# A change to a kernel

A Trainium2 kernel in raw Bass for eight cores. Each change is traced through the code before it is run; then its result is given, and at the end why.

## The inputs

From the reference program:

~~~python
kernel_name = 'mk_sandwich_d1_jaxref_2048_d97cb2'
~~~

The reference program's inputs, by name, type and shape, before any split over the cores:

~~~text
L0_attn_x: float32 [2, 8192, 2048]
L0_attn_q_a_w: float32 [2048, 1536]
L0_attn_q_a_ln_w: float32 [1536]
L0_attn_q_b_w: float32 [1536, 3072]
L0_attn_kv_a_w: float32 [2048, 576]
L0_attn_kv_a_ln_w: float32 [512]
L0_attn_kv_b_w: float32 [512, 4096]
L0_attn_o_w: float32 [2048, 2048]
L0_ffn_SU_ug: float32 [2048]
L0_ffn_SU_dp: float32 [8192]
L0_ffn_Wscale_ug: float32 [16384]
L0_ffn_Wscale_dp: float32 [2048]
L0_ffn_W_up: float32 [8192, 2048]
L0_ffn_W_gate: float32 [8192, 2048]
L0_ffn_W_down: float32 [2048, 8192]
~~~

## The kernel

This version passes the check below. Parts that the changes do not touch are left out, as marked.

~~~python
import contextlib
import math
import numpy as np
import ml_dtypes
import concourse.bass as bass
import concourse.mybir as mybir
from concourse.bass_utils import run_bass_kernel_spmd
F32 = mybir.dt.float32
BF16 = mybir.dt.bfloat16
AF = mybir.ActivationFunctionType
ALU = mybir.AluOpType
AX = mybir.AxisListType
D = 2048
H = 16
QK = 192
VD = 128
# ... lines 17 to 27 left out
T = 8192
OWN = T // 4
NT = OWN // 128
NKT = T // 128
NCH = OWN // 512
# ... lines 33 to 37 left out
def build_program():
    nc = bass.Bass("TRN2", target_bir_lowering=False)
    def din(name, shape, dt):
        return nc.dram_tensor(name, shape, dt, kind="ExternalInput")
    x_own = din("x_own", [OWN, D], F32)
# ... lines 43 to 72 left out
    ospill = nc.dram_tensor("ospill", [H * VD, OWN], BF16)
    x2d = nc.dram_tensor("x2d", [OWN, D], F32)
    zd = nc.dram_tensor("zd", [INTER, OWN], BF16)
    wdp = nc.dram_tensor("wdp", [INTER, D], BF16)
    with contextlib.ExitStack() as ctx:
        def sbuf(name, shape, dt):
            return ctx.enter_context(nc.sbuf_tensor(name, shape, dt))
        def sem(name):
            return ctx.enter_context(nc.semaphore(name))
        AR1 = sbuf("AR1", [128, 24576], F32)
        AR2 = sbuf("AR2", [128, 24576], F32)
        def v32(ar, off, n):
            return ar[:, off:off + n]
        def vbf(ar, off, n):
            return ar.ap().bitcast(BF16)[:, 2 * off:2 * off + n]
        onesb = sbuf("onesb", [128, 128], BF16)
        identb = sbuf("identb", [128, 128], BF16)
# ... lines 90 to 95 stand in the diff
        upsc_cols = sbuf("upsc_cols", [128, 64], F32)
        wscg_cols = sbuf("wscg_cols", [128, 64], F32)
        m64 = sbuf("m64", [128, 128], BF16)
        bns8 = sbuf("bns8", [128, 192], F32)
        mv8 = sbuf("mv8", [128, 16], F32)
        rst8 = sbuf("rst8", [128, 16], F32)
        nmr8 = sbuf("nmr8", [128, 8], F32)
        wqc_sb = sbuf("wqc_sb", [128, 12], F32)
        wkvc_sb = sbuf("wkvc_sb", [128, 4], F32)
        suug_sb = sbuf("suug_sb", [128, 16], F32)
        bnst = sbuf("bnst", [128, 24], F32)
        mvt = sbuf("mvt", [128, 2], F32)
        rstdt = sbuf("rstdt", [128, 4], F32)
        sstat = sbuf("sstat", [128, 16], F32)
        fc = sbuf("fc", [128, 5], F32)
# ... lines 111 to 114 left out
        g1 = ctx.enter_context(nc.psum_tensor("g1", [128, 1024], F32))
        g2 = ctx.enter_context(nc.psum_tensor("g2", [128, 1024], F32))
        g34 = ctx.enter_context(nc.psum_tensor("g34", [128, 1024], F32))
        g5 = ctx.enter_context(nc.psum_tensor("g5", [128, 512], F32))
        g6 = ctx.enter_context(nc.psum_tensor("g6", [128, 512], F32))
        g3 = g34.ap()[:, 0:512]
        g4 = g34.ap()[:, 512:1024]
        psA = g34.ap().bitcast(BF16)[:, 0:1024]
        psB = g34.ap().bitcast(BF16)[:, 1024:2048]
# ... lines 124 to 126 left out
        def stage_end(e, n):
            e.drain().then_inc(s_stage, 1)
            e.wait_ge(s_stage, ENGINES * n)
        def transposes16(e, src, ident, done):
            for j in range(16):
                t = e.transpose((psA if j < 8 else psB)[:, (j % 8) * 128:(j % 8) * 128 + 128],
                                src[:, j * 128:(j + 1) * 128], ident[:, :])
            t.then_inc(done, 1)
        def bn_stats4(e, src, done):
            for j in range(4):
                e.bn_stats(out=bnst[:, j * 6:(j + 1) * 6], in_=src[:, j * 512:(j + 1) * 512])
            e.drain()
            e.bn_aggr(out=mvt[:, 0:2], in_=bnst[:, :]).then_inc(done, 1)
        def ln_rstd(e, done):
            e.activation(out=rstdt[:, 0:1], in_=mvt[:, 1:2], func=AF.Ln, bias=fc[:, 0:1])
            e.drain()
            e.activation(out=rstdt[:, 1:2], in_=rstdt[:, 0:1], func=AF.Exp,
                         scale=-0.5).then_inc(done, 1)
        def evict16(e, dst, done):
            e.copy(out=dst[:, 0:1024], in_=psA[:, :])
            e.drain()
            e.copy(out=dst[:, 1024:2048], in_=psB[:, :]).then_inc(done, 1)
# ... lines 149 to 151 left out
        def const_sp(e):
            for dst, src in ((onesb, ones_bf), (identb, ident_bf), (identf, ident_f32),
                             (h128f, h128), (wqc_sb, wq_cols), (wkvc_sb, wkv_cols),
                             (suug_sb, su_ug_cols), (m64, m64_in), (fc, fconst)):
                e.dma_start(out=dst[:, :], in_=src.ap()).then_inc(s_const, 16)
# ... lines 157 to 159 left out
        def const_dve(e):
            e.wait_ge(s_const, 16 * N_CONST)
            e.memset(onesf[:, :], 1.0)
            e.drain()
            e.tensor_tensor(out=upsc_cols[:, :], in0=upsc_cols[:, :], in1=colscr[:, 0:64],
                            op=ALU.mult)
# ... lines 166 to 171 stand in the diff
            e.drain()
        qaw_bf = vbf(AR1, 0, 16 * 1536)
        qan_own = vbf(AR1, 12288, 12 * OWN)
        qan3 = qan_own.rearrange("p (c t) -> p c t", c=12)
        qatmp = v32(AR2, 4096, 1536)
        ln1tm = vbf(AR2, 5632, 2048)
        ln1fm = vbf(AR2, 6656, 2048)
        sqscr = v32(AR2, 7680, 512)
# ... lines 180 to 188 left out
        def a_sp(e):
            for i in range(NT):
                if i >= 2:
                    e.wait_ge(a_ln, i - 1)
                e.dma_start(out=AR2[:, (i % 2) * 2048:(i % 2) * 2048 + 2048],
                            in_=x_own[i * 128:(i + 1) * 128, :]).then_inc(a_x[i % 2], 16)
        def a_dve(e):
            for i in range(NT):
                xt = AR2[:, (i % 2) * 2048:(i % 2) * 2048 + 2048]
# ... lines 198 to 200 left out
                e.tensor_scalar(out=ln1tm, in0=xt, scalar1=mvt[:, 0:1], scalar2=rstdt[:, 1:2],
                                op0=ALU.subtract, op1=ALU.mult).then_inc(a_ln, 1)
                e.wait_ge(a_tmp, i + 1)
                for k3 in range(3):
# ... lines 205 to 208 left out
                    e.drain()
                e.tensor_tensor(out=sstat[:, 3:4], in0=sstat[:, 0:1], in1=sstat[:, 1:2], op=ALU.add)
                e.drain()
                e.tensor_tensor(out=sstat[:, 4:5], in0=sstat[:, 3:4], in1=sstat[:, 2:3],
                                op=ALU.add).then_inc(a_ssq, 1)
                e.wait_ge(a_qrstd, i + 1)
                e.tensor_scalar(out=ln1tm[:, 0:1536], in0=qatmp, scalar1=rstdt[:, 2:3],
                                scalar2=None, op0=ALU.mult).then_inc(a_qan, 1)
        def a_act(e):
            e.wait_ge(s_const, 16 * N_CONST)
            for i in range(NT):
# ... lines 220 to 226 left out
                e.drain()
                e.copy(out=qatmp[:, 1024:1536], in_=ps4[:, :]).then_inc(a_tmp, 1)
                e.wait_ge(a_ssq, i + 1)
                e.activation(out=rstdt[:, 3:4], in_=sstat[:, 4:5], func=AF.Ln, scale=1.0 / QL,
                             bias=fc[:, 1:2])
                e.drain()
                e.activation(out=rstdt[:, 2:3], in_=rstdt[:, 3:4], func=AF.Exp, scale=-0.5,
                             bias=fc[:, 2:3]).then_inc(a_qrstd, 1)
# ... lines 235 to 237 left out
                e.drain()
                e.copy(out=qan3[:, 8:12, i * 128:(i + 1) * 128],
                       in_=psB[:, 0:512].rearrange("p (c t) -> p c t", c=4)).then_inc(a_qev, 1)
# ... lines 241 to 285 left out
        def b_sync(e):
# ... lines 287 to 304 left out
            e.wait_ge(b_sp, 32 * NCH)
        def b_pe(e):
            def tail(t):
                e.wait_ge(b_rope, t + 1)
                if t > 0:
                    e.wait_ge(b_tev, t)
                for h in range(16):
                    e.transpose(psTn[:, h * 128:(h + 1) * 128],
                                qtm[t % 2][:, h * 192:h * 192 + 128], identb[:, :])
                for p in range(8):
                    m = e.transpose(psTr[:, p * 128:(p + 1) * 128],
                                    qrt[t % 2][:, p * 128:(p + 1) * 128], identb[:, :])
                m.then_inc(b_tp, 1)
            e.wait_ge(b_fold, 1)
            for t in range(NT):
                for half in range(2):
                    if t > 0 or half > 0:
                        e.wait_ge(b_ev, 2 * t + half)
# ... lines 323 to 334 left out
            e.transpose(g5[0:16, 0:128], colscr[:, 64:80], identf[:, :]).then_inc(b_t1, 1)
            e.wait_ge(b_m2, 1)
            e.transpose(g6[0:1, 0:16], colscr[0:16, 80:81], identf[0:16, 0:16]).then_inc(b_t2, 1)
        def b_act(e):
            def tail(t):
                if t % 4 == 0 and t > 0:
                    e.wait_ge(b_sp, 32 * (t // 4))
                e.wait_ge(b_tp, t + 1)
                tau = t % 4
                e.copy(out=qstn.rearrange("p (h t) -> p h t", h=16)[:, :, tau * 128:(tau + 1) * 128],
                       in_=psTn[:, :].rearrange("p (h t) -> p h t", h=16))
                e.copy(out=qstr.rearrange("p (h t) -> p h t", h=8)[:, :, tau * 128:(tau + 1) * 128],
                       in_=psTr[:, 0:1024].rearrange("p (h t) -> p h t", h=8)).then_inc(b_tev, 1)
# ... lines 348 to 365 left out
        def b_dve(e):
# ... lines 367 to 372 left out
            for t in range(NT):
# ... lines 374 to 379 left out
                ct, st = [x.rearrange("p (h d) -> p h d", h=16) for x in cs_sl[t % 2]]
# ... lines 381 to 439 left out
        def dec_at(i, half):
            if i < 5:
                return []
            wd, part = (i - 5) // 4, (i - 5) % 4
# ... lines 444 to 449 left out
        def c_sp(e):
            def load(i):
                if i >= 3:
                    e.wait_ge(c_ln, i - 2)
                e.dma_start(out=xk[i % 3], in_=x_batch[i * 128:(i + 1) * 128, :]
                            ).then_inc(c_x[i % 3], 16)
# ... lines 456 to 467 left out
            for i in range(NKT + 5):
                if i + 2 < NKT:
                    load(i + 2)
                if i >= 6 and (i - 6) % 4 == 1:
                    wd = (i - 6) // 4
# ... lines 473 to 481 left out
            def stats(i):
                e.wait_ge(c_x[i % 3], 16 * (i // 3 + 1))
                for j in range(4):
                    e.bn_stats(out=bnst[:, j * 6:(j + 1) * 6], in_=xk[i % 3][:, j * 512:(j + 1) * 512])
                e.drain()
                e.bn_aggr(out=bns8[:, (i % 2) * 2:(i % 2) * 2 + 2], in_=bnst[:, :]).then_inc(c_bn, 1)
# ... lines 488 to 559 left out
        def c_act(e):
            def rstd(i):
# ... lines 562 to 567 left out
                e.activation(out=bns8[:, 8 + i % 2:9 + i % 2], in_=bns8[:, 10:11], func=AF.Exp,
                             scale=-0.5).then_inc(c_rstd, 1)
            def t_evict(i):
                if i >= 2:
                    e.wait_ge(c_mm, i - 1)
                e.wait_ge(c_tp, i + 1)
                e.copy(out=ln1fmK[i % 2][:, 0:1024], in_=psA[:, :])
                e.copy(out=ln1fmK[i % 2][:, 1024:2048], in_=psB[:, :]).then_inc(c_fm, 1)
            def dec_evict(wd, g):
# ... lines 577 to 586 left out
                else:
                    tau, hg = (g - 16) // 4, (g - 16) % 4
# ... lines 589 to 591 left out
            def lt_evict(i):
                e.wait_ge(c_ktp, i + 1)
                wd, tau = i // 4, i % 4
# ... lines 595 to 606 left out
            for i in range(NKT + 5):
# ... lines 608 to 615 left out
                if i < NKT:
                    e.wait_ge(c_ssq, i + 1)
                    e.activation(out=bns8[:, 11:12], in_=bns8[:, 4 + i % 2:5 + i % 2], func=AF.Ln,
                                 bias=fc[:, 1:2])
# ... lines 620 to 624 left out
                    e.activation(out=kvc_tm[i % 2], in_=psKA[:, :], func=AF.Copy,
                                 scale=bns8[:, 12:13]).then_inc(c_kvc, 1)
# ... lines 627 to 630 left out
        def c_pe(e):
            def tr(i):
                e.wait_ge(c_ln, i + 1)
                if i > 0:
                    e.wait_ge(c_fm, i)
                transposes16(e, ln1tmK[i % 2], identb, c_tp)
            def dec(wd, g):
# ... lines 638 to 643 left out
                for cc in range(4):
# ... lines 645 to 648 left out
                    else:
                        tau, hg = (g - 16) // 4, (g - 16) % 4
# ... lines 651 to 811 left out
        def d_act(e):
            def den(u):
                s = den_slot(u)
                e.wait_ge(d_sc, s + 1)
                e.activation(out=lnd, in_=psS[s % 3][:, 0:512], func=AF.Ln,
                             scale=2.0 ** DEN_LOG2).then_inc(d_exp, 1)
                e.drain()
                if u >= 2:
                    e.wait_ge(d_out, u - 1)
                e.activation(out=rec[u % 2], in_=lnd, func=AF.Exp, scale=-1.0,
                             bias=fc[:, 4:5]).then_inc(d_rec, 1)
            for u, (h, w) in enumerate(UNITS):
                for kg in range(KSTEPS[w]):
# ... lines 825 to 829 left out
                    e.activation(out=exp2[n % NX][:, :, c0:512], in_=psS2[s % 3][:, :, c0:512],
                                 func=AF.Exp, bias=nbias[:, h:h + 1]).then_inc(d_exp, 1)
# ... lines 832 to 834 left out
        def d_dve(e):
# ... lines 836 to 843 left out
            for u, (h, w) in enumerate(UNITS):
                acc, acc2 = dacc[u % 2], dacc2[u % 2]
                for kg in range(KSTEPS[w]):
# ... lines 847 to 849 left out
                    if kg >= 8 * w:
                        r = kg % 2
                        e.tensor_tensor(out=x[:, :, c0:c0 + 128], in0=x[:, :, c0:c0 + 128],
                                        in1=maskT[:, r * 256:(r + 1) * 256].rearrange(
                                            "p (s q) -> p s q", s=2), op=ALU.mult).then_inc(d_msk, 1)
                        e.drain()
                    if kg == 0:
                        e.tensor_copy(out=acc, in_=expS[n % NX]).then_inc(d_acc, 1)
                    else:
                        e.tensor_tensor(out=acc2[:, :, c0:512], in0=acc2[:, :, c0:512],
                                        in1=x[:, :, c0:512], op=ALU.add).then_inc(d_acc, 1)
                    e.drain()
# ... lines 862 to 865 left out
                e.tensor_tensor(out=dsum, in0=acc[:, 0:512], in1=acc[:, 512:1024], op=ALU.add)
                e.drain()
                e.tensor_copy(out=dhi[u % 2], in_=dsum)
                e.drain()
# ... lines 870 to 1081 stand in the diff
        psF = [g5, g6]
        h_w = [sem(f"h_w{s}") for s in range(4)]
        h_wd = [sem("h_wd0"), sem("h_wd1")]
        h_wsc = sem("h_wsc")
        h_gate, h_up, h_silu, h_mid = sem("h_gate"), sem("h_up"), sem("h_silu"), sem("h_mid")
# ... lines 1087 to 1089 left out
        def folds_at(f, w):
            if w > 1 or f == 0:
                return []
            if f == NF - 1:
                return [(f - 1 + w, q) for q in range(4)]
            return [(f - 1, 2 * w), (f - 1, 2 * w + 1)]
        def h_ring_load(e, f):
            for k in range(2):
                if f >= 2:
                    e.wait_ge(h_up, 4 * (f - 1))
                e.dma_start(out=ring[(2 * f + k) % 4][:, :], in_=wug[(2 * f + k) * 128:
# ... lines 1101 to 1106 stand in the diff
            for f in range(NF):
                if f >= 2:
                    h_ring_load(e, f)
                    e.wait_ge(h_f, 4 * (f - 1))
                e.dma_start(out=wdf[f % 2][:, :], in_=wdn[f * 128:(f + 1) * 128, :]
                            ).then_inc(h_wd[f % 2], 16)
        def h_pe(e):
            def had(n):
                e.wait_ge(h_mid, n + 1)
                if n >= 2:
                    e.wait_ge(h_yev, n - 1)
                e.matmul(psY[n % 2][:, :], h128b_sb[:, :], mid[n % 2][:, :], start=True, stop=True
                         ).then_inc(h_y, 1)
# ... lines 1120 to 1150 left out
        def h_act(e):
            def evict(n):
                f, w = n // NCH, n % NCH
                if w == 0 and f > ZRES:
                    e.wait_ge(h_zst[0], 16 * (f - ZRES))
                if w == 2 and f > 0:
                    e.wait_ge(h_zst[1], 16 * f)
                dst = zst[w // 2] if (w >= 2 or f >= ZRES) else zc[f]
# ... lines 1159 to 1161 left out
            for n in range(NF * NCH):
# ... lines 1163 to 1166 left out
                e.activation(out=sg[n % 2][:, :], in_=psG[n % 2], func=AF.Silu,
                             scale=wscg_cols[:, f:f + 1]).then_inc(h_silu, 1)
# ... lines 1169 to 1171 left out
        def h_dve(e):
            def fold_evict(f, q):
# ... lines 1174 to 1176 left out
                e.scalar_tensor_tensor(out=wdo[f % 2][:, q * 512:(q + 1) * 512],
                                       in0=psF[q % 2][:, :], scalar=math.sqrt(0.5),
                                       in1=wsc_bc[:, q * 512:(q + 1) * 512],
                                       op0=ALU.mult, op1=ALU.mult).then_inc(h_fev, 1)
            e.wait_ge(h_wsc, 16)
            for n in range(NF * NCH):
# ... lines 1183 to 1189 left out
                e.scalar_tensor_tensor(out=mid[n % 2][:, :], in0=psU[n % 2],
                                       scalar=upsc_cols[:, f:f + 1], in1=sg[n % 2][:, :],
                                       op0=ALU.mult, op1=ALU.mult).then_inc(h_mid, 1)
        def h_sp(e):
            e.dma_start(out=wsc_bc[:, :], in_=wsc_dp_bc.ap()).then_inc(h_wsc, 16)
            def fold_store(f):
                e.wait_ge(h_fev, 4 * f + 4)
                e.dma_start(out=wdp[f * 128:(f + 1) * 128, :], in_=wdo[f % 2][:, :]
                            ).then_inc(h_wst[f % 2], 16)
            for f in range(NF):
                if f > 0:
                    fold_store(f - 1)
                if f == NF - 1:
                    fold_store(f)
                if f >= ZRES:
                    e.wait_ge(h_yev, NCH * f + 2)
                    e.dma_start(out=zd[f * 128:(f + 1) * 128, 0:1024], in_=zst[0][:, :]
                                ).then_inc(h_zst[0], 16)
# ... lines 1208 to 1217 stand in the diff
        i_w = [sem(f"i_w{s}") for s in range(4)]
        NZ0 = (NF - ZRES) // 4
        i_z = [sem(f"i_z{s}") for s in range(4)]
        i_mm, i_acc, i_ev, i_bs = sem("i_mm"), sem("i_acc"), sem("i_ev"), sem("i_bs")
        i_bn, i_rstd, i_nmr, i_nrm, i_x3 = (sem("i_bn"), sem("i_rstd"), sem("i_nmr"), sem("i_nrm"),
# ... lines 1223 to 1232 left out
        def i_sp(e):
            for k in range(8 * NS):
                g, aq = k // NS, k % NS
                if k == 0:
                    e.wait_ge(h_up, 4 * (NF - 1))
                    e.wait_ge(h_wst[0], 16 * (NF // 2))
                    e.wait_ge(h_wst[1], 16 * (NF // 2))
                elif k == 2:
                    e.wait_ge(h_up, 4 * NF)
                elif k >= 4:
                    wait_slot_used(e, k - 4)
                e.dma_start(out=ring[k % 4].rearrange("p (a o) -> p a o", a=4),
                            in_=wdp.ap().rearrange("(b a) o -> b a o", a=64)[
                                :, aq * 4:(aq + 1) * 4, (g % 4) * 512:(g % 4 + 1) * 512]
                            ).then_inc(i_w[k % 4], 16)
        def i_pool(e):
            e.wait_ge(h_up, 4 * NF)
            e.wait_ge(h_zst[0], 16 * (NF - ZRES))
            for s in range(NZ0):
# ... lines 1252 to 1258 stand in the diff
            e.wait_ge(h_y, NF * NCH)
            e.wait_ge(h_zst[1], 16 * NF)
            e.dma_start(out=xt[0][:, :], in_=x2d[0:128, :]).then_inc(i_x2, 16)
            for s in range(NS):
# ... lines 1263 to 1269 stand in the diff
                                "(a p) t -> p a t", p=128)).then_inc(i_z[q % 4], 16)
            for t in range(8):
                e.wait_ge(i_x3, t + 1)
                e.dma_start(out=out[t * 128:(t + 1) * 128, :], in_=xt[1][:, :]).then_inc(i_out, 16)
                if t < 7:
                    e.dma_start(out=xt[0][:, :], in_=x2d[(t + 1) * 128:(t + 2) * 128, :]
                                ).then_inc(i_x2, 16)
            for t in range(8):
# ... lines 1278 to 1280 left out
                e.dma_start(out=xq[t][:, :], in_=x2d[(8 + t) * 128:(9 + t) * 128, :]
# ... lines 1282 to 1286 left out
            e.wait_ge(i_out, 16 * NT)
        def i_pe(e):
# ... lines 1289 to 1294 left out
            e.wait_ge(h_fev, 4 * NF)
            e.wait_ge(h_yev, 4 * NF)
# ... lines 1297 to 1320 left out
        def i_act(e):
            def tail(j):
                t = j % 8
                e.wait_ge(i_bn, j + 1)
                e.activation(out=rst8[:, t:t + 1], in_=mv8[:, 2 * t + 1:2 * t + 2], func=AF.Ln,
                             bias=fc[:, 0:1])
                e.drain()
                e.activation(out=rst8[:, 8 + t:9 + t], in_=rst8[:, t:t + 1], func=AF.Exp,
                             scale=-0.5).then_inc(i_rstd, 1)
                dst = xt[1] if j < 8 else xt[j % 2]
                e.wait_ge(i_nmr, j + 1)
                if 0 < j < 8:
                    e.wait_ge(i_out, 16 * j)
                elif j == 8:
                    e.wait_ge(i_x3, 8)
                elif j == 9:
                    e.wait_ge(i_out, 16 * 8)
                elif j > 9:
                    e.wait_ge(i_x3, j - 1)
                e.activation(out=dst[:, :], in_=stash[t][:, :], func=AF.Identity,
                             scale=rst8[:, 8 + t:9 + t], bias=nmr8[:, t:t + 1]).then_inc(i_nrm, 1)
            e.wait_ge(h_zst[1], 16 * NF)
# ... lines 1343 to 1352 left out
        def i_dve(e):
            def tail(j):
                t = j % 8
                e.bn_aggr(out=mv8[:, 2 * t:2 * t + 2], in_=bns8[:, t * 24:(t + 1) * 24]
                          ).then_inc(i_bn, 1)
                e.wait_ge(i_rstd, j + 1)
                e.scalar_tensor_tensor(out=nmr8[:, t:t + 1], in0=mv8[:, 2 * t:2 * t + 1], scalar=-1.0,
                                       in1=rst8[:, 8 + t:9 + t], op0=ALU.mult, op1=ALU.mult
                                       ).then_inc(i_nmr, 1)
                if j < 8:
                    e.wait_ge(i_x2, 16 * (j + 1))
                    dst, nrm, res = xt[1], xt[1], xt[0]
                else:
                    e.wait_ge(i_xq[t % 2], 16 * (t // 2 + 1))
                    dst, nrm, res = xq[t], xt[j % 2], xq[t]
                e.wait_ge(i_nrm, j + 1)
                e.tensor_tensor(out=dst[:, :], in0=nrm[:, :], in1=res[:, :], op=ALU.add
                                ).then_inc(i_x3, 1)
            for g in range(8):
# ... lines 1372 to 1375 left out
                if g % 4 == 3:
                    e.drain()
                    for t in range(8):
                        tail((g // 4) * 8 + t)
        with nc.Block() as block:
            @block.tensor
            def _(e):
                a_pe(e)
                stage_end(e, 1)
                b_pe(e)
                stage_end(e, 2)
                c_pe(e)
                stage_end(e, 3)
                d_pe(e)
# ... lines 1390 to 1397 stand in the diff
            def _(e):
                a_act(e)
                stage_end(e, 1)
                b_act(e)
                stage_end(e, 2)
                c_act(e)
                stage_end(e, 3)
                d_act(e)
# ... lines 1406 to 1413 stand in the diff
            def _(e):
                const_dve(e)
                a_dve(e)
                stage_end(e, 1)
                b_dve(e)
                stage_end(e, 2)
                c_dve(e)
                stage_end(e, 3)
                d_dve(e)
# ... lines 1423 to 1430 stand in the diff
            def _(e):
                a_pool(e)
                stage_end(e, 1)
                b_pool(e)
# ... lines 1435 to 1445 stand in the diff
            def _(e):
                const_sp(e)
                a_sp(e)
                stage_end(e, 1)
                b_sync(e)
                stage_end(e, 2)
                c_sp(e)
                stage_end(e, 3)
                d_sp(e)
# ... lines 1455 to 1462 stand in the diff
def _host_inputs(inputs):
    x = np.ascontiguousarray(np.asarray(inputs["L0_attn_x"], dtype=np.float32)
                             .reshape(2 * T, D))
    q_a_w = np.ascontiguousarray(inputs["L0_attn_q_a_w"], dtype=np.float32)
# ... lines 1467 to 1545 left out
~~~

## The check

Each version is built for the chip and then run in the instruction-level simulator with its race detector on. The run must end, and the outputs must be finite and agree with the reference within bounds. A version can fail by a data race, a semaphore race, a deadlock, NaN or inf, wrong values, a read of memory that it has not written, or a refusal by the build. The simulator fills memory that was never written with NaN and refuses most reads of bytes that still belong to an earlier tile.

## Change 1, to the kernel above

~~~diff
--- before.py
+++ after.py
@@ -90,6 +90,7 @@
         identf = sbuf("identf", [128, 128], F32)
         h128f = sbuf("h128f", [128, 128], F32)
         hsu_sb = sbuf("hsu_sb", [128, 16 * 128], BF16)
+        hsun_sb = sbuf("hsun_sb", [128, 12 * 128], BF16)
         h128b_sb = sbuf("h128b_sb", [128, 128], BF16)
         colscr = sbuf("colscr", [128, 256], F32)
         rowscr = sbuf("rowscr", [16, 512], F32)
@@ -166,6 +167,10 @@
             for c in range(16):
                 e.tensor_scalar(out=hsu_sb[:, c * 128:(c + 1) * 128], in0=h128f[:, :],
                                 scalar1=suug_sb[:, c:c + 1], scalar2=1.0 / math.sqrt(2048.0),
+                                op0=ALU.mult, op1=ALU.mult)
+            for c in range(4, 16):
+                e.tensor_scalar(out=hsun_sb[:, (c - 4) * 128:(c - 3) * 128], in0=h128f[:, :],
+                                scalar1=suug_sb[:, c:c + 1], scalar2=-1.0 / math.sqrt(2048.0),
                                 op0=ALU.mult, op1=ALU.mult)
             e.tensor_scalar(out=h128b_sb[:, :], in0=h128f[:, :], scalar1=0.125,
                             scalar2=None, op0=ALU.mult).then_inc(s_folded, 1)
@@ -870,212 +875,222 @@
                 e.tensor_tensor(out=dlo[u % 2], in0=dsum, in1=dhi[u % 2], op=ALU.subtract
                                 ).then_inc(d_hl, 1)
             finish(NU - 1)
-        NW2 = OWN // 256
-        oww = vbf(AR1, 0, 16 * 2048)
-        ohw = [vbf(AR1, 16384 + s * 2048, 16 * 256) for s in range(2)]
-        aofb = [v32(AR2, 12288, 4096), v32(AR2, 16384, 4096)]
-        atm2 = [v32(AR2, 4096, 2048), v32(AR1, 20480, 2048)]
-        lnout = v32(AR2, 6144, 2048)
-        x2t = [v32(AR2, 8192 + s * 2048, 2048) for s in range(2)]
+        oww = vbf(AR2, 5120, 16 * 2048)
+        h_sb = vbf(AR1, 0, 16 * OWN)
+        xres = [v32(AR1, 16384 + s * 2048, 2048) for s in range(2)]
+        aon = v32(AR1, 20480, 2048)
+        oT = [vbf(AR1, 22528 + s * 1024, 2048) for s in range(2)]
+        ln3fm = [vbf(AR2, s * 2048, 16 * 256) for s in range(2)]
+        ln3tm = vbf(AR2, 4096, 2048)
+        fA = [v32(AR2, 21504 + s * 256, 256) for s in range(2)]
+        fB = [v32(AR2, 22016 + s * 256, 256) for s in range(4)]
+        psE = [g1.ap()[:, 0:512], g1.ap()[:, 512:1024], g2.ap()[:, 0:512], g2.ap()[:, 512:1024]]
+        psT = psA
+        psH = [g4, g5.ap(), g6.ap()]
+        st1, mv1, rs1, nm1 = (bns8[:, 0:24], bns8[:, 24:26], bns8[:, 28:29], bns8[:, 30:31])
+        st2, mv2, rs2 = bns8[:, 32:56], bns8[:, 56:58], bns8[:, 60:61]
+        lt1, lt2 = bns8[:, 62:63], bns8[:, 63:64]
         e_ow = sem("e_ow")
         e_oh = [sem("e_oh0"), sem("e_oh1")]
         e_xb = [sem("e_xb0"), sem("e_xb1")]
-        e_mm, e_ev, e_tp, e_at = sem("e_mm"), sem("e_ev"), sem("e_tp"), sem("e_at")
-        e_bn, e_rstd, e_ln, e_x2 = sem("e_bn"), sem("e_rstd"), sem("e_ln"), sem("e_x2")
+        e_mm, e_bn, e_rstd, e_nrm, e_x2 = (sem("e_mm"), sem("e_bn"), sem("e_rstd"), sem("e_nrm"),
+                                           sem("e_x2"))
+        e_bn2, e_rstd2, e_ln, e_tp, e_tev = (sem("e_bn2"), sem("e_rstd2"), sem("e_ln"), sem("e_tp"),
+                                             sem("e_tev"))
+        e_hm, e_hev, e_hb, e_h = sem("e_hm"), sem("e_hev"), sem("e_hb"), sem("e_h")
         e_st = [sem("e_st0"), sem("e_st1")]
-        def psdc(dc):
-            if dc < 8:
-                return (g1, g2)[dc // 4], (dc % 4) * 256
-            return (g3, g4, g5, g6)[(dc - 8) // 2], ((dc - 8) % 2) * 256
-        def e_pool(e):
+        NWH = OWN // 256
+        def h_group(it, dc):
+            if dc not in (1, 2) or it < 3:
+                return None
+            wd, g = (it - 3) // 2, (it - 3) % 2 * 2 + dc - 1
+            return (wd, g) if wd < NWH else None
+        def e_pool_early(e):
             e.dma_start(out=oww.rearrange("p (c n) -> p c n", c=16),
                         in_=o_w.ap().rearrange("(c p) n -> p c n", p=128)).then_inc(e_ow, 16)
+        def e_pool(e):
+            for t in range(NT):
+                if t >= 2:
+                    e.wait_ge(e_mm, 4 * (t - 1))
+                e.dma_start(out=oT[t % 2].rearrange("p (hh t) -> p hh t", hh=16),
+                            in_=ospill[:, :].rearrange("(hh p) t -> p hh t", p=128)[
+                                :, :, t * 128:(t + 1) * 128]).then_inc(e_oh[t % 2], 16)
         def e_sp(e):
-            def load_heads(w):
-                if w >= 2:
-                    e.wait_ge(e_mm, w - 1)
-                e.dma_start(out=ohw[w % 2].rearrange("p (hh t) -> p hh t", hh=16),
-                            in_=ospill[:, :].rearrange("(hh p) t -> p hh t", p=128)[
-                                :, :, w * 256:(w + 1) * 256]).then_inc(e_oh[w % 2], 16)
-            def residual(w):
-                for tau in range(2):
-                    i = w * 2 + tau
-                    if i >= 1:
-                        e.wait_ge(e_x2, i)
-                    e.dma_start(out=AR2[:, (w % 2) * 2048:(w % 2) * 2048 + 2048],
-                                in_=x_own[i * 128:(i + 1) * 128, :]).then_inc(e_xb[w % 2], 16)
-                    e.wait_ge(e_x2, i + 1)
-                    e.dma_start(out=x2d[i * 128:(i + 1) * 128, :], in_=x2t[w % 2][:, :]
-                                ).then_inc(e_st[w % 2], 16)
-            load_heads(0)
-            for w in range(NW2):
-                if w + 1 < NW2:
-                    load_heads(w + 1)
-                if w > 0:
-                    residual(w - 1)
-            residual(NW2 - 1)
-            e.wait_ge(e_st[0], 16 * NW2)
-            e.wait_ge(e_st[1], 16 * NW2)
+            def load(t):
+                if t >= 2:
+                    e.wait_ge(e_st[t % 2], 16 * (t // 2))
+                    e.wait_ge(e_ln, t - 1)
+                e.dma_start(out=xres[t % 2], in_=x_own[t * 128:(t + 1) * 128, :]
+                            ).then_inc(e_xb[t % 2], 16)
+            load(0)
+            load(1)
+            for t in range(NT):
+                e.wait_ge(e_x2, t + 1)
+                e.dma_start(out=x2d[t * 128:(t + 1) * 128, :], in_=xres[t % 2]
+                            ).then_inc(e_st[t % 2], 16)
+                if t + 2 < NT:
+                    load(t + 2)
+            e.wait_ge(e_st[0], 16 * (NT // 2))
+            e.wait_ge(e_st[1], 16 * (NT // 2))
         def e_pe(e):
-            def tail(w):
-                for tau in range(2):
-                    i = 2 * w + tau
-                    if tau == 0:
-                        e.wait_ge(e_ev, min(w + 2, NW2))
-                    if i > 0:
-                        e.wait_ge(e_at, i)
-                    for dc in range(16):
-                        t = e.transpose((g1 if dc < 8 else g2)[:, (dc % 8) * 128:(dc % 8) * 128 + 128],
-                                        aofb[w % 2][:, dc * 256 + tau * 128:dc * 256 + (tau + 1) * 128],
-                                        identf[:, :])
-                    t.then_inc(e_tp, 1)
+            def tr(t, half):
+                e.wait_ge(e_ln, t + 1)
+                if 2 * t + half > 0:
+                    e.wait_ge(e_tev, 2 * t + half)
+                for j in range(8):
+                    m = e.transpose(psT[:, j * 128:(j + 1) * 128],
+                                    ln3tm[:, (half * 8 + j) * 128:(half * 8 + j + 1) * 128],
+                                    identb[:, :])
+                m.then_inc(e_tp, 1)
+            def had(wd, g):
+                if g == 0:
+                    e.wait_ge(e_tev, 4 * (wd + 1))
+                for i in range(4):
+                    n = (wd * 4 + g) * 4 + i
+                    if n >= 3 and (n - 3) % 2 == 1:
+                        e.wait_ge(e_hev, (n - 3) // 2 + 1)
+                    elif n >= 3:
+                        e.wait_ge(e_hb, (n - 3) // 2 + 1)
+                    for k in range(4):
+                        c = 4 * k + i
+                        minus = bin(g & k).count("1") % 2
+                        lhs = hsun_sb[:, (c - 4) * 128:(c - 3) * 128] if minus else \
+                            hsu_sb[:, c * 128:(c + 1) * 128]
+                        m = e.matmul(psH[n % 3][:, 0:256], lhs,
+                                     ln3fm[wd % 2][:, c * 256:(c + 1) * 256],
+                                     start=(k == 0), stop=(k == 3))
+                    m.then_inc(e_hm, 1)
             e.wait_ge(e_ow, 16)
-            for w in range(NW2):
-                if w > 0:
-                    e.wait_ge(e_ev, w)
-                if w > 1:
-                    e.wait_ge(e_at, 2 * (w - 1))
-                if w > 0:
-                    for _ in range(16):
-                        e.matmul(g1[:, 0:512], onesb[:, :], hsu_sb[:, 0:512], start=True, stop=True)
-                e.wait_ge(e_oh[w % 2], 16 * (w // 2 + 1))
-                for dc in range(16):
-                    pst, col = psdc(dc)
-                    for hh in range(16):
-                        m = e.matmul(pst[:, col:col + 256],
-                                     oww[:, hh * 2048 + dc * 128:hh * 2048 + (dc + 1) * 128],
-                                     ohw[w % 2][:, hh * 256:(hh + 1) * 256],
-                                     start=(hh == 0), stop=(hh == 15))
-                m.then_inc(e_mm, 1)
-                if w > 0:
-                    tail(w - 1)
-            tail(NW2 - 1)
+            for it in range(NT + 3):
+                for dc in range(4):
+                    if it < NT:
+                        if dc == 0:
+                            e.wait_ge(e_oh[it % 2], 16 * (it // 2 + 1))
+                        if it > 0:
+                            e.wait_ge(e_nrm, 4 * (it - 1) + dc + 1)
+                        for hh in range(16):
+                            m = e.matmul(psE[dc], oT[it % 2][:, hh * 128:(hh + 1) * 128],
+                                         oww[:, hh * 2048 + dc * 512:hh * 2048 + (dc + 1) * 512],
+                                         start=(hh == 0), stop=(hh == 15))
+                        m.then_inc(e_mm, 1)
+                    if dc == 0 and 2 <= it < NT + 2:
+                        tr(it - 2, 1)
+                    if h_group(it, dc):
+                        had(*h_group(it, dc))
+                    if dc == 3 and 1 <= it < NT + 1:
+                        tr(it - 1, 0)
         def e_act(e):
-            def tail(w):
-                for tau in range(2):
-                    i = 2 * w + tau
-                    e.wait_ge(e_tp, i + 1)
-                    if i >= 2:
-                        e.wait_ge(e_ln, i - 1)
-                    e.copy(out=atm2[tau][:, 0:1024], in_=g1[:, :])
+            def t_evict(t, half):
+                wd = t // 2
+                if t % 2 == 0 and half == 0 and wd >= 2:
+                    e.wait_ge(e_hm, 16 * (wd - 1))
+                e.wait_ge(e_tp, 2 * t + half + 1)
+                e.copy(out=ln3fm[wd % 2].rearrange("p (c t) -> p c t", c=16)[
+                           :, half * 8:(half + 1) * 8, (t % 2) * 128:(t % 2) * 128 + 128],
+                       in_=psT[:, :].rearrange("p (c t) -> p c t", c=8)).then_inc(e_tev, 1)
+            def h_evict(wd, g):
+                for p in range(2):
+                    j = (wd * 4 + g) * 2 + p
+                    if j >= 2:
+                        e.wait_ge(e_hb, j - 1)
+                    e.wait_ge(e_hm, 2 * j + 2)
+                    e.copy(out=fA[j % 2], in_=psH[(2 * j + 1) % 3][:, 0:256]).then_inc(e_hev, 1)
+            for it in range(NT + 3):
+                if 2 <= it < NT + 2:
+                    t_evict(it - 2, 1)
+                if 1 <= it < NT + 1:
+                    t = it - 1
+                    e.wait_ge(e_bn2, t + 1)
+                    e.activation(out=lt2, in_=mv2[:, 1:2], func=AF.Ln, bias=fc[:, 0:1])
                     e.drain()
-                    e.copy(out=atm2[tau][:, 1024:2048], in_=g2[:, :]).then_inc(e_at, 1)
-                    e.wait_ge(e_bn, i + 1)
-                    ln_rstd(e, e_rstd)
-            for w in range(NW2):
-                e.wait_ge(e_mm, w + 1)
-                a = aofb[w % 2]
-                e.copy(out=a[:, 0:1024], in_=g1[:, :])
-                e.copy(out=a[:, 1024:2048], in_=g2[:, :])
-                e.copy(out=a[:, 2048:2560], in_=g3[:, :])
-                e.copy(out=a[:, 2560:3072], in_=g4[:, :])
-                e.copy(out=a[:, 3072:3584], in_=g5[:, :])
+                    e.activation(out=rs2, in_=lt2, func=AF.Exp, scale=-0.5).then_inc(e_rstd2, 1)
+                if h_group(it, 1):
+                    h_evict(*h_group(it, 1))
+                if h_group(it, 2):
+                    h_evict(*h_group(it, 2))
+                if it < NT:
+                    e.wait_ge(e_bn, it + 1)
+                    e.activation(out=lt1, in_=mv1[:, 1:2], func=AF.Ln, bias=fc[:, 0:1])
+                    e.drain()
+                    e.activation(out=rs1, in_=lt1, func=AF.Exp, scale=-0.5).then_inc(e_rstd, 1)
+                    e.drain()
+                    if it > 0:
+                        e.wait_ge(e_x2, it)
+                    for dc in range(4):
+                        e.activation(out=aon[:, dc * 512:(dc + 1) * 512], in_=psE[dc], func=AF.Copy,
+                                     scale=rs1).then_inc(e_nrm, 1)
+                if 1 <= it < NT + 1:
+                    t_evict(it - 1, 0)
+        def e_dve(e):
+            def stats(t, dc):
+                e.wait_ge(e_mm, 4 * t + dc + 1)
+                e.bn_stats(out=st1[:, dc * 6:(dc + 1) * 6], in_=psE[dc])
+            def butterfly(wd, g):
+                for p in range(2):
+                    j = (wd * 4 + g) * 2 + p
+                    even = psH[(2 * j) % 3][:, 0:256]
+                    e.wait_ge(e_hev, j + 1)
+                    e.tensor_tensor(out=fB[2 * p], in0=even, in1=fA[j % 2], op=ALU.add)
+                    e.tensor_tensor(out=fB[2 * p + 1], in0=even, in1=fA[j % 2], op=ALU.subtract
+                                    ).then_inc(e_hb, 1)
                 e.drain()
-                e.copy(out=a[:, 3584:4096], in_=g6[:, :]).then_inc(e_ev, 1)
-                if w > 0:
-                    tail(w - 1)
-            tail(NW2 - 1)
-        def e_dve(e):
-            for i in range(NT):
-                w, tau = i // 2, i % 2
-                e.wait_ge(e_at, i + 1)
-                bn_stats4(e, atm2[tau], e_bn)
-                e.wait_ge(e_rstd, i + 1)
-                e.tensor_scalar(out=lnout[:, :], in0=atm2[tau][:, :], scalar1=mvt[:, 0:1],
-                                scalar2=rstdt[:, 1:2], op0=ALU.subtract, op1=ALU.mult
-                                ).then_inc(e_ln, 1)
+                for p in range(2):
+                    for s, op in ((0, ALU.add), (2, ALU.subtract)):
+                        c = 4 * g + p + s
+                        m = e.tensor_tensor(out=h_sb[:, c * OWN + wd * 256:c * OWN + (wd + 1) * 256],
+                                            in0=fB[p], in1=fB[p + 2], op=op)
+                m.then_inc(e_h, 1)
                 e.drain()
-                e.wait_ge(e_xb[w % 2], 16 * (2 * (w // 2) + tau + 1))
-                n = 2 * (w // 2) + tau
-                if n > 0:
-                    e.wait_ge(e_st[w % 2], 16 * n)
-                e.tensor_tensor(out=x2t[w % 2][:, :], in0=lnout[:, :],
-                                in1=AR2[:, (w % 2) * 2048:(w % 2) * 2048 + 2048],
-                                op=ALU.add).then_inc(e_x2, 1)
-        h_sb = vbf(AR2, 0, 16 * OWN)
-        fA = [v32(AR1, c * 512, 512) for c in range(16)]
-        fB = [v32(AR1, 8192 + c * 512, 512) for c in range(16)]
-        ln3fm = vbf(AR1, 16384, 16 * 512)
-        ln3v = ln3fm.rearrange("p (c t) -> p c t", c=16)
-        ln3tm = vbf(AR1, 20480, 2048)
-        xb3 = v32(AR1, 21504, 2048)
-        g_x, g_bn, g_rstd, g_ln = sem("g_x"), sem("g_bn"), sem("g_rstd"), sem("g_ln")
-        g_tp, g_fm, g_mm, g_ev, g_h = sem("g_tp"), sem("g_fm"), sem("g_mm"), sem("g_ev"), sem("g_h")
-        def g_sp(e):
-            for i in range(NT):
-                if i >= 1:
-                    e.wait_ge(g_ln, i)
-                e.dma_start(out=xb3[:, :], in_=x2d[i * 128:(i + 1) * 128, :]).then_inc(g_x, 16)
-        def g_dve(e):
-            for w in range(NCH):
-                for tau in range(4):
-                    i = w * 4 + tau
-                    e.wait_ge(g_x, 16 * (i + 1))
-                    bn_stats4(e, xb3, g_bn)
-                    e.wait_ge(g_rstd, i + 1)
-                    e.tensor_scalar(out=ln3tm[:, :], in0=xb3[:, :], scalar1=mvt[:, 0:1],
-                                    scalar2=rstdt[:, 1:2], op0=ALU.subtract, op1=ALU.mult
-                                    ).then_inc(g_ln, 1)
-                e.wait_ge(g_ev, 16 * (w + 1))
-                cur, nxt = fA, fB
-                for st in range(4):
-                    step = 1 << st
-                    for c in range(16):
-                        dst = nxt[c][:, :] if st < 3 else h_sb[:, c * OWN + w * 512:
-                                                               c * OWN + w * 512 + 512]
-                        t = e.tensor_tensor(out=dst, in0=cur[c & ~step][:, :], in1=cur[c | step][:, :],
-                                            op=ALU.subtract if c & step else ALU.add)
-                    if st == 3:
-                        t.then_inc(g_h, 1)
+            for it in range(NT + 3):
+                if it < NT:
+                    stats(it, 0)
+                if 1 <= it < NT + 1:
+                    t = it - 1
+                    e.wait_ge(e_rstd, t + 1)
+                    e.scalar_tensor_tensor(out=nm1, in0=mv1[:, 0:1], scalar=-1.0, in1=rs1,
+                                           op0=ALU.mult, op1=ALU.mult)
                     e.drain()
-                    cur, nxt = nxt, cur
-        def g_act(e):
-            for w in range(NCH):
-                for tau in range(4):
-                    i = w * 4 + tau
-                    e.wait_ge(g_bn, i + 1)
-                    ln_rstd(e, g_rstd)
-                    e.wait_ge(g_tp, i + 1)
-                    if w > 0:
-                        e.wait_ge(g_mm, 16 * w)
-                    e.copy(out=ln3v[:, 0:8, tau * 128:(tau + 1) * 128],
-                           in_=psA[:, :].rearrange("p (c t) -> p c t", c=8))
+                    e.wait_ge(e_nrm, 4 * t + 4)
+                    e.wait_ge(e_xb[t % 2], 16 * (t // 2 + 1))
+                    e.scalar_tensor_tensor(out=xres[t % 2], in0=aon, scalar=nm1, in1=xres[t % 2],
+                                           op0=ALU.add, op1=ALU.add).then_inc(e_x2, 1)
                     e.drain()
-                    e.copy(out=ln3v[:, 8:16, tau * 128:(tau + 1) * 128],
-                           in_=psB[:, :].rearrange("p (c t) -> p c t", c=8)).then_inc(g_fm, 1)
-                if w > 0:
-                    e.wait_ge(g_h, w)
-                for c in range(16):
-                    e.wait_ge(g_mm, 16 * w + c + 1)
-                    e.copy(out=fA[c][:, :], in_=(g5, g6)[c % 2][:, :]).then_inc(g_ev, 1)
-        def g_pe(e):
-            for w in range(NCH):
-                for tau in range(4):
-                    i = w * 4 + tau
-                    e.wait_ge(g_ln, i + 1)
-                    if i > 0:
-                        e.wait_ge(g_fm, i)
-                    transposes16(e, ln3tm, identb, g_tp)
-                e.wait_ge(g_fm, 4 * (w + 1))
-                for c in range(16):
-                    n = 16 * w + c
-                    if n >= 2:
-                        e.wait_ge(g_ev, n - 1)
-                    e.matmul((g5, g6)[c % 2][:, :], hsu_sb[:, c * 128:(c + 1) * 128],
-                             ln3fm[:, c * 512:(c + 1) * 512], start=True, stop=True
-                             ).then_inc(g_mm, 1)
+                    for j in range(4):
+                        e.bn_stats(out=st2[:, j * 6:(j + 1) * 6],
+                                   in_=xres[t % 2][:, j * 512:(j + 1) * 512])
+                    e.drain()
+                    e.bn_aggr(out=mv2, in_=st2).then_inc(e_bn2, 1)
+                if it < NT:
+                    stats(it, 1)
+                if 1 <= it < NT + 1:
+                    t = it - 1
+                    e.wait_ge(e_rstd2, t + 1)
+                    if t > 0:
+                        e.wait_ge(e_tp, 2 * t)
+                    e.tensor_scalar(out=ln3tm, in0=xres[t % 2], scalar1=mv2[:, 0:1], scalar2=rs2,
+                                    op0=ALU.subtract, op1=ALU.mult).then_inc(e_ln, 1)
+                if h_group(it, 1):
+                    butterfly(*h_group(it, 1))
+                if it < NT:
+                    stats(it, 2)
+                if h_group(it, 2):
+                    butterfly(*h_group(it, 2))
+                if it < NT:
+                    stats(it, 3)
+                    e.drain()
+                    e.bn_aggr(out=mv1, in_=st1).then_inc(e_bn, 1)
         NF = INTER // 128
         ZRES = 36
-        P0 = [vbf(AR1, a * 512, 1024) for a in range(ZRES)]
-        P1 = [vbf(AR2, a * 512, 1024) for a in range(NF - ZRES)]
+        P0 = [vbf(AR2, a * 512, 1024) for a in range(ZRES)]
+        P1 = [vbf(AR1, a * 512, 1024) for a in range(NF - ZRES)]
         zc = P0 + P1
-        wdf = [vbf(AR1, 18432 + s * 1024, 2048) for s in range(2)]
-        wdo = [vbf(AR1, 20480 + s * 1024, 2048) for s in range(2)]
-        wsc_bc = v32(AR1, 22528, 2048)
-        ring = [vbf(AR2, 16384 + s * 1024, 2048) for s in range(4)]
-        sg = [v32(AR2, 20480 + s * 512, 512) for s in range(2)]
-        mid = [vbf(AR2, 21504 + s * 256, 512) for s in range(2)]
-        zst = [vbf(AR2, 22016 + s * 512, 1024) for s in range(2)]
+        wdf = [vbf(AR2, 18432 + s * 1024, 2048) for s in range(2)]
+        wdo = [vbf(AR2, 20480 + s * 1024, 2048) for s in range(2)]
+        wsc_bc = v32(AR2, 22528, 2048)
+        ring = [vbf(AR1, 16384 + s * 1024, 2048) for s in range(4)]
+        sg = [v32(AR1, 20480 + s * 512, 512) for s in range(2)]
+        mid = [vbf(AR1, 21504 + s * 256, 512) for s in range(2)]
+        zst = [vbf(AR1, 22016 + s * 512, 1024) for s in range(2)]
         psU = [g1.ap()[:, 0:512], g2.ap()[:, 0:512]]
         psG = [g1.ap()[:, 512:1024], g2.ap()[:, 512:1024]]
         psY = [g3, g4]
@@ -1101,6 +1116,9 @@
                                                                    (2 * f + k + 1) * 128, :]
                             ).then_inc(h_w[(2 * f + k) % 4], 16)
         def h_pool_early(e):
+            e.wait_ge(e_ln, NT)
+            e.wait_ge(e_st[0], 16 * (NT // 2))
+            e.wait_ge(e_st[1], 16 * (NT // 2))
             h_ring_load(e, 0)
             h_ring_load(e, 1)
         def h_pool(e):
@@ -1208,10 +1226,10 @@
                 e.wait_ge(h_yev, NCH * f + 4)
                 e.dma_start(out=zd[f * 128:(f + 1) * 128, 1024:2048], in_=zst[1][:, :]
                             ).then_inc(h_zst[1], 16)
-        stash = ([vbf(AR1, 18432 + t * 1024, 2048) for t in range(6)]
-                 + [vbf(AR2, 14336 + t * 1024, 2048) for t in range(2)])
-        xt = [v32(AR2, 20480 + s * 2048, 2048) for s in range(2)]
-        xq = [v32(AR1, t * 2048, 2048) for t in range(8)]
+        stash = ([vbf(AR2, 18432 + t * 1024, 2048) for t in range(6)]
+                 + [vbf(AR1, 14336 + t * 1024, 2048) for t in range(2)])
+        xt = [v32(AR1, 20480 + s * 2048, 2048) for s in range(2)]
+        xq = [v32(AR2, t * 2048, 2048) for t in range(8)]
         psD = [g1.ap()[:, 0:512], g1.ap()[:, 512:1024], g2.ap()[:, 0:512], g2.ap()[:, 512:1024],
                g3, g4, g5.ap(), g6.ap()]
         NS = 16
@@ -1252,7 +1270,7 @@
                 a = ZRES + 4 * s
                 if s >= 4:
                     e.wait_ge(i_z[s % 4], 16 * (s // 4))
-                e.dma_start(out=AR2.ap().bitcast(BF16)[:, s * 4096:(s + 1) * 4096].rearrange(
+                e.dma_start(out=AR1.ap().bitcast(BF16)[:, s * 4096:(s + 1) * 4096].rearrange(
                                 "p (a t) -> p a t", t=1024),
                             in_=zd[a * 128:(a + 4) * 128, 0:1024].rearrange("(a p) t -> p a t", p=128)
                             ).then_inc(i_z[s % 4], 16)
@@ -1263,7 +1281,7 @@
                 q = NZ0 + s
                 wait_slot_used(e, 3 * NS + s)
                 e.wait_ge(i_z[q % 4], 16 * (q // 4))
-                ar, col = (AR1, s * 4 * 1024) if s * 4 < ZRES else (AR2, (s * 4 - ZRES) * 1024)
+                ar, col = (AR2, s * 4 * 1024) if s * 4 < ZRES else (AR1, (s * 4 - ZRES) * 1024)
                 e.dma_start(out=ar.ap().bitcast(BF16)[:, col:col + 4096].rearrange(
                                 "p (a t) -> p a t", t=1024),
                             in_=zd[s * 512:(s + 1) * 512, 1024:2048].rearrange(
@@ -1390,8 +1408,6 @@
                 stage_end(e, 4)
                 e_pe(e)
                 stage_end(e, 5)
-                g_pe(e)
-                stage_end(e, 6)
                 h_pe(e)
                 i_pe(e)
             @block.scalar
@@ -1406,8 +1422,6 @@
                 stage_end(e, 4)
                 e_act(e)
                 stage_end(e, 5)
-                g_act(e)
-                stage_end(e, 6)
                 h_act(e)
                 i_act(e)
             @block.vector
@@ -1423,8 +1437,6 @@
                 stage_end(e, 4)
                 e_dve(e)
                 stage_end(e, 5)
-                g_dve(e)
-                stage_end(e, 6)
                 h_dve(e)
                 i_dve(e)
             @block.gpsimd
@@ -1435,11 +1447,11 @@
                 stage_end(e, 2)
                 c_pool(e)
                 stage_end(e, 3)
+                e_pool_early(e)
                 stage_end(e, 4)
                 e_pool(e)
+                h_pool_early(e)
                 stage_end(e, 5)
-                h_pool_early(e)
-                stage_end(e, 6)
                 h_pool(e)
                 i_pool(e)
             @block.sync
@@ -1455,8 +1467,6 @@
                 stage_end(e, 4)
                 e_sp(e)
                 stage_end(e, 5)
-                g_sp(e)
-                stage_end(e, 6)
                 h_sp(e)
                 i_sp(e)
     return nc
~~~

### Trace

1. The diff, hunk by hunk.
   - SBUF: adds `hsun_sb` [128, 1536] bf16.
   - `const_dve`: fills it for c = 4..15 with scale -1/sqrt(2048).
   - Stages e and g become one stage e. It has new layouts in AR1/AR2, psE (g1, g2), psT (bank g3), psH (g4, g5, g6) and new `e_*` semaphores. `oww` is loaded by Pool between stage_end 3 and 4.
   - Stages h and i: AR1 and AR2 are exchanged in P0, P1, wdf, wdo, wsc_bc, ring, sg, mid, zst, stash, xt, xq and two DMA targets.
   - `h_pool_early`: gains three waits and moves before stage_end 5.
   - Blocks: the g calls and stage_end 6 go from all five engines.

2. Space. AR1 and AR2 take 196608 bytes. The printed small tensors, with `hsun_sb` at 3072, sum to 14060 bytes, giving 210668. The usable size is about 208 KiB, so about 2,200 bytes remain for the tensors of lines 111 to 114, which are left out. `nbias` and similar columns are small, so the printed lines give no refusal, but the margin is thin.

3. Layout of stage e in words.
   - AR1: h_sb 0–16384, xres 16384–20480, aon 20480–22528, oT 22528–24576.
   - AR2: ln3fm 0–4096, ln3tm 4096–5120, oww 5120–21504, fA 21504–22016, fB 22016–23040.
   - Nothing overlaps. The bank lists psE, psT and psH are disjoint too.

4. Does the early `oww` load hit memory stage d uses? It follows stage_end 3, so stage c is finished. The AR2 extents of stage d are in left-out lines. The exchange of AR1 and AR2 is consistent with a free span there, but no printed line proves it. PE reads after `e.wait_ge(e_ow, 16)`. This stays an open risk.

5. Head tiles. Pool's load t waits `e_mm` 4(t-1): t=2 waits 4, which is tile 0 finished; t=15 waits 56, tile 13. PE waits `e_oh[it % 2]` at 16*(it//2+1): 16, 16, 32, and last 128. Load t+2 is issued only after PE used tile t, so no two DMAs in flight share a semaphore.

6. psE. PE at it, dc waits `e_nrm` 4(it-1)+dc+1, the ACT read of that bank. DVE's `bn_stats` read precedes `e_bn`, which ACT awaits before any of the four copies, so both readers are done. `st1` rewritten by stats(it+1,0)? That waits `e_mm` 4(it+1)+1, which follows e_nrm, hence e_bn. Closed.

7. LayerNorm one. ACT drains between Ln and Exp and again before using rs1. `aon` is rewritten only after `e_x2` reaches it. DVE reads aon after `e_nrm` 4t+4, drains after nm1, and computes aon + nm1 + x with nm1 = -mean·rs1, equal to the removed subtract/multiply/add. ACT rewrites rs1 after the next `e_bn`, which comes behind nm1 in DVE order.

8. xres. load(t) for t≥2 waits store t-2 (`e_st[t % 2]` 16*(t//2)) and `e_ln` t-1. At t=2: 16 and 1. At t=15: 112 and 14. DVE waits `e_xb` 16*(t//2+1). The mv2/rs2 handshake runs through e_bn2 and e_rstd2, one tile at a time; DVE reads both before issuing the next aggregate.

9. Transposes. ln3tm for tile t waits `e_tp` 2t, both halves of t-1. tr(t,half) waits `e_tev` 2t+half. t_evict at even t, wd≥2, waits `e_hm` 16(wd-1): at t=4, 16, all of window 0. Could the order stall at it=3? PE runs dc0, then tr(1,1), which needs e_ln 2 (DVE, it=2) and e_tev 3 (ACT, end of it=2). ACT then evicts tr(1,1), giving e_tev 4, and had(0,0) at dc1 needs exactly 4. No cycle.

10. psH ring of three. n=3 reuses the bank of n=0, an even index read by DVE, and waits e_hb 1. n=4 waits e_hev 1 for n=1. n=5 waits e_hb 2 for n=2. Butterfly 0 needs e_hev 1, which needs e_hm 2: n=0 and 1 only, so n=3 is not circular. DVE reaches butterfly(0,0) after stats(3,1), and PE issued that dc1 matmul before `had`. stats(3,2) and the second butterfly match PE's dc2 order; stats(3,3) follows. At it=18 h_group gives window 7, groups 2 and 3, the last ones. fA[j%2] waits e_hb j-1, freeing j-2. Each bank has one reader kind per use, so there is no bank conflict.

11. Arithmetic of the transform. PE sums blocks 4k+i with sign popcount(g&k); minus needs k≥1, so c≥4 and the hsun index c-4 is in 0..11. DVE then forms i0+i1+i2+i3, i0-i1+i2-i3, i0+i1-i2-i3, i0-i1-i2+i3 into 4g+0..3. This is the natural 16-point transform of the removed four-step butterfly. A drain separates the fB writes from their reads, and another closes each group. The group (0,0) is a non-empty tuple, so it is true. `hsun_sb` is complete long before, by the stage barriers.

12. Operand legality. The butterfly has one PSUM input and one SBUF input, within the rule of the Trainium skill's "PSUM — Partial Sum Buffer" that a VectorE instruction takes at most one PSUM tensor input. Matmul outputs are 512 or 256 fp32, at most one bank. Each accumulation group has its bank to itself, so no start flag clears another group. Transposes fill aligned bf16 runs.

13. `h_pool_early`. The ring at AR1 16384–20480 is exactly xres. It waits e_ln 16 (the last DVE reads) and both e_st at 128 (all stores landed). No other engine reads xres. This closes the suspicion of overwriting live data. Pool finishes e_pool first, and none of these waits depends on Pool's stage_end 5.

14. Exchanged layout in h and i. h_sb is AR1 0–16384 and P0 AR2 0–18432; P1, stash, xt, xq and both zd DMA targets move together, so each old overlap relation is mirrored. sg over aon and wdf/wdo over oww are first written after stage_end 5. x2d is fully stored before that barrier. Removing g takes away only the reload of x2d; all five engines lose the same barrier, so the stage counts agree.

15. Weighing. The riskiest proven access is the early ring load over xres, closed by the waits on `e_ln` and `e_st`. The two items without a printed closing line are stage d's use of AR2 5120–21504 and the space left for lines 111–114. Nothing printed leads to a failure, so the forecast is that the version passes.

Verdict before the run: it passes the check (chance of passing: 82 in 100).

### Result

The version passed the check. It also gave the right result on a Trainium2 chip.

## Why change 1 passed

A near version deadlocked:

~~~text
DeadlockException: Deadlock detected!
simulate(): machine quiescent with 5 timeline(s) still parked — deadlock:
  Core 0: DVE waits for ACT, ACT waits for PE, PE waits for DVE.
  Core 0: DVE is stuck at I-55944 (EventSemaphore, just before kernel.py:1070): e_rstd2 (Sem187) is 2 and must be >= 3. ACT I-45742 (Activation, kernel.py:1008) would add 1, but comes 5 instructions after I-45737, where ACT is stuck; 13 more instructions would add to it.
[cut]
~~~

From that version to this one:

~~~diff
--- before.py
+++ after.py
@@ -999,6 +999,4 @@
                 if 2 <= it < NT + 2:
                     t_evict(it - 2, 1)
-                if h_group(it, 1):
-                    h_evict(*h_group(it, 1))
                 if 1 <= it < NT + 1:
                     t = it - 1
@@ -1007,4 +1005,6 @@
                     e.drain()
                     e.activation(out=rs2, in_=lt2, func=AF.Exp, scale=-0.5).then_inc(e_rstd2, 1)
+                if h_group(it, 1):
+                    h_evict(*h_group(it, 1))
                 if h_group(it, 2):
                     h_evict(*h_group(it, 2))
~~~

The easiest place to break is the order inside `e_act` once the Hadamard groups start at it = 3. ACT's second eviction, j = 1, waits `e.wait_ge(e_hm, 2 * j + 2)`, that is 4. The fourth `e_hm` comes from n = 3, which PE may start only after `e_hb` 1, and that increment is in DVE's `butterfly`. Before it in the same trip, DVE stands at `e.wait_ge(e_rstd2, t + 1)`, which is 3 for t = 2. So ACT must issue the `rs2` activation with `.then_inc(e_rstd2, 1)` before `h_evict(*h_group(it, 1))`. The code does.

The near version put that `h_evict` first. Its message shows the ring: DVE waits for ACT, ACT for PE, PE for DVE, with `e_rstd2` at 2 where 3 is needed. ACT is stuck at I-45737, five instructions before the increment at I-45742. That fits the j = 1 wait (likely; its semaphore is cut): copy, `e_bn2` wait, Ln, drain, Exp.

With the shipped order, DVE's third `e_bn2` depends on no Hadamard work, so `e_rstd2` reaches 3. DVE writes `ln3tm` and enters `butterfly`, where `e_hev` 1 comes from ACT's j = 0 copy, which follows the Exp and needs only `e_hm` 2, and PE's n = 3 follows. The deciding rule, each queue's program order against its semaphore waits, comes from the code and the message.

The trace in hindsight. No step that bears on the result is false; in step 1, Pool loses only `stage_end` 6, since it had no g call. Steps 9 and 10 decide the deadlock question but only in part: they test `e_tev` 4 and the three psH banks, while the wait on `e_rstd2` 3 that stands before DVE's first `butterfly`, and ACT's order of Exp before `h_evict`, are not traced. Step 10 takes DVE to the butterfly straight "after stats(3,1)". The near version hung exactly there.

Steps 2 and 4 rested on left-out lines. The pass settles that the tensors fit (the printed sum, 210668 bytes, recounts correctly) and that the detector found no race with stage d over `oww`. The separate correct run on the chip supports the outcome there.

To carry over. When a software pipeline is interleaved across PE, ACT and DVE with a small PSUM ring, list each engine's waits for the first full trip in program order, and check that the increment another engine needs is issued before any wait that depends on that engine's later work.
